# A change to a kernel

A Trainium2 kernel in raw Bass. Each change is traced through the code before it is run; then its result is given, and at the end why.

## The inputs

From the reference program:

~~~python
kernel_name = 'mk_sandwich_d1_jaxref_r4_3a0c24'
~~~

The reference program's inputs, by name, type and shape:

~~~text
L0_attn_x: float32 [16, 1024, 256]
L0_attn_Wq: float32 [256, 256]
L0_attn_Wk: float32 [256, 256]
L0_attn_Wv: float32 [256, 256]
L0_attn_Wo: float32 [256, 256]
L0_attn_lambda_q1: float32 [8]
L0_attn_lambda_k1: float32 [8]
L0_attn_lambda_q2: float32 [8]
L0_attn_lambda_k2: float32 [8]
L0_attn_subln_g: float32 [16]
L0_ffn_gate_w: float32 [32, 256]
L0_ffn_gate_b: float32 [32]
L0_ffn_w1: float32 [32, 257, 1024]
L0_ffn_w2: float32 [32, 1025, 256]
~~~

## The kernel

This version passes the check below. Parts that the changes do not touch are left out, as marked.

~~~python
import math
from contextlib import ExitStack
import numpy as np
import concourse.bass as bass
from concourse import mybir
F32 = mybir.dt.float32
BF16 = mybir.dt.bfloat16
ALU = mybir.AluOpType
ACT = mybir.ActivationFunctionType
AX = mybir.AxisListType
P = 128
S, D = 1024, 256
HEADS, HD = 16, 8
QKH = 2 * HEADS
VD = 2 * HD
EXPERTS, HIDDEN, TOPK = 32, 1024, 8
TILES = S // P
KC = D // P
HALF = S // 2
# ... lines 20 to 22 left out
QUAD = 4
# ... lines 24 to 26 left out
SCALE = HD ** -0.5
EPS = 1e-5
# ... lines 29 to 47 left out
def hinted(nc, eng, first, end, slot=None):
    head = {} if slot is None else {eng.engine: slot}
    return nc.Fori(first, end, engines=(eng.engine,), hint_back_edge=True, head_slot=head)
class Build:
    def __init__(self, nc, io, batches, ctx):
        self.nc, self.io, self.B = nc, io, batches
        def shared(name, shape):
            return ctx.enter_context(nc.sbuf_tensor(name, shape, F32))
# ... lines 56 to 60 left out
        def scratch(name, shape, dtype):
            return nc.dram_tensor(name, shape, dtype).ap()
# ... lines 63 to 68 left out
        self.x1_scr = scratch("x1", (b * S, D), F32)
        self.pick_scr = scratch("picked", (b * EXPERTS, S), F32)
        self.o_scr = scratch("expert_out", (b * EXPERTS, D), F32)
    def project(self):
        nc, io, B = self.nc, self.io, self.B
        CHUNKS = 2 * KC
        RING = CHUNKS
        pairs = B // 2
        with ExitStack() as ctx:
            def sb(name, shape, dt=F32):
                return ctx.enter_context(nc.sbuf_tensor("pr_" + name, shape, dt))
            def sem(name):
                return ctx.enter_context(nc.semaphore("pr_" + name))
# ... lines 82 to 85 left out
            eps, minus_half, zeros = sb("eps", [P, TILES]), sb("minus_half", [P, TILES]), sb("zeros", [P, TILES])
            x_in = sb("x_in", [P, 2, TILES, D])
            stats, mean_var = sb("stats", [P, TILES, 6]), sb("mean_var", [P, TILES, 2])
            var, rstd = sb("var", [P, TILES]), sb("rstd", [P, TILES])
            shift, bias = sb("shift", [P, TILES]), sb("bias", [P, TILES])
# ... lines 91 to 96 left out
            ps_t = ctx.enter_context(nc.psum_tensor("pr_ps_t", [P, 2, HALF], F32))
            ps_q = ctx.enter_context(nc.psum_tensor("pr_ps_q", [P, 2, S], F32))
            ps_v = ctx.enter_context(nc.psum_tensor("pr_ps_v", [P, 2, 2 * D], F32))
            const_loaded, later_loaded, pool_set = sem("const_loaded"), sem("later_loaded"), sem("pool_set")
            ones_set, stacks_loaded = sem("ones_set"), sem("stacks_loaded")
            x_loaded = [sem("x_loaded0"), sem("x_loaded1")]
            var_done, rstd_done, xn_ready = sem("var_done"), sem("rstd_done"), sem("xn_ready")
# ... lines 104 to 110 left out
            dve_step, pool_step, passed = sem("dve_step"), sem("pool_step"), sem("passed")
# ... lines 112 to 128 left out
            def _(sp):
# ... lines 130 to 154 left out
                def batch(n, u, more):
                    if more:
                        load(n + 3, 1 - u)
                    for ch in range(CHUNKS):
                        scr = self.q_scr if ch < KC else self.k_scr
                        sp.wait_ge(part3_done, CHUNKS * n + ch + 1 + 2)
                        dst = scr[bass.ds(n * QKH, QKH)]
# ... lines 162 to 186 left out
            def _(pool):
# ... lines 188 to 194 left out
                def scale(m):
                    pool.wait_ge(var_done, m + 1)
                    nc.gpsimd.tensor_tensor(var[:], mean_var[:, :, 1], eps[:], ALU.add).then_inc(pool_step, 1)
                    pool.wait_ge(pool_step, 3 * m + 1)
                    if not (isinstance(m, int) and m == 0):
                        pool.wait_ge(xn_ready, m)
                    nc.gpsimd.tensor_tensor(rstd[:], var[:], minus_half[:], ALU.pow).then_inc(pool_step, 1)
                    pool.wait_ge(pool_step, 3 * m + 2)
                    nc.gpsimd.tensor_tensor(shift[:], mean_var[:, :, 0], rstd[:], ALU.mult).then_inc(pool_step, 1)
                    pool.wait_ge(pool_step, 3 * m + 3)
                    nc.gpsimd.tensor_tensor(bias[:], zeros[:], shift[:], ALU.subtract).then_inc(rstd_done, 1)
                def add(c, ch):
# ... lines 207 to 232 left out
            def _(act):
# ... lines 234 to 239 left out
                def normalise(m, u):
# ... lines 241 to 243 left out
                    for t in range(TILES):
                        last = nc.scalar.activation(xn[:, t], x_in[:, u, t], ACT.Identity, bias=bias[:, t:t + 1],
                                                    scale=rstd[:, t:t + 1])
# ... lines 247 to 287 left out
            def _(dve):
# ... lines 289 to 291 left out
                def statistics(m, i, u):
                    dve.wait_ge(x_loaded[u], 16 * (i + 1))
                    if not (isinstance(m, int) and m == 0):
                        dve.wait_ge(var_done, m)
                    for t in range(TILES):
                        last = nc.vector.bn_stats(stats[:, t], x_in[:, u, t])
                    last.then_inc(dve_step, 1)
                    dve.wait_ge(dve_step, m + 1)
                    if not (isinstance(m, int) and m == 0):
                        dve.wait_ge(rstd_done, m)
                    dve.sem_inc(passed, 1)
                    for t in range(TILES):
                        last = nc.vector.bn_aggr(mean_var[:, t], stats[:, t])
                    last.then_inc(var_done, 1)
# ... lines 306 to 310 left out
                def slot(n, i, u, ch, has, more, more2):
# ... lines 312 to 315 left out
                    first, second = (from_odd[:, 0], from_odd[:, 1]) if ch % 2 else (rotated[:, ch // 2, 0],
# ... lines 317 to 337 left out
            def _(pe):
                pe.sem_inc(v_done, 8)
                pe.wait_ge(const_loaded, 16 * CONSTS)
                def transposes(m, banks):
                    pe.wait_ge(xn_ready, m + 1)
                    for j in banks:
                        pe.wait_ge(t_copied, 4 * m + j - 1 + 2)
                        for t in range(4):
                            last = nc.tensor.transpose(ps_t[:, j % 2, t * P:(t + 1) * P],
                                                       xn[:, 4 * (j // KC) + t, (j % KC) * P:(j % KC + 1) * P], ident[:])
                        last.then_inc(t_done, 1)
                def slot(n, i, u, ch, has, more, more2):
# ... lines 350 to 354 left out
                    for half in range(2):
                        for k in range(KC):
                            last = nc.tensor.matmul(
# ... lines 358 to 363 left out
                    for j in range(2):
                        t = 2 * ch + j
                        for k in range(KC):
                            last = nc.tensor.matmul(
# ... lines 368 to 372 left out
    def attend(self):
        nc, io, B = self.nc, self.io, self.B
        quads = B * QKH // QUAD
        BUFS = STACK_BUFS
# ... lines 377 to 384 left out
        TRIES = QUAD * TILES
        SIDE = TRIES // 2
        BLK = 32
        BLOCKS = HALF // BLK
        loops = quads // BUFS - 1
        PE_HEAD, ACT_HEAD, DVE_HEAD = 200, 144, 192
        with ExitStack() as ctx:
            def sb(name, shape, dt=F32):
                return ctx.enter_context(nc.sbuf_tensor("at_" + name, shape, dt))
            def sem(name):
                return ctx.enter_context(nc.semaphore("at_" + name))
# ... lines 396 to 399 left out
            zeros, negated, rest = sb("zeros", [P, BLK]), sb("negated", [P, BLK]), sb("rest", [P, BLK])
# ... lines 401 to 403 left out
            second, both = sb("second", [P, BLOCKS, VD]), sb("both", [P, BLOCKS])
# ... lines 405 to 407 left out
            sixteen_eps, minus_half = sb("sixteen_eps", [P, BLOCKS]), sb("minus_half", [P, BLOCKS])
# ... lines 409 to 412 left out
            ps_m = ctx.enter_context(nc.psum_tensor("at_ps_m", [P, 2, S], F32))
            ps_o = ctx.enter_context(nc.psum_tensor("at_ps_o", [P, HALF], F32))
# ... lines 415 to 423 left out
            max_stored, attn_done, out_done = sem("max_stored"), sem("attn_done"), sem("out_done")
# ... lines 425 to 430 left out
            passed = sem("passed")
# ... lines 432 to 578 left out
            def _(act):
                act.wait_ge(lam_dots, 1)
                nc.scalar.activation(lam_exp[:], lam_dot[:], ACT.Exp).then_inc(lam_exps, 1)
                act.sem_inc(exp_done, SLOTS)
                act.sem_inc(sums_read, 1)
                def exponentials(n, u, first, end):
                    for j in range(first, end):
# ... lines 586 to 588 left out
                        nc.scalar.activation(e[:, j % E_BUFS], ps_e[:, bank(u, j)], ACT.Exp,
                                             scale=SCALE).then_inc(exp_done, 1)
                def copy_sums(n, c):
                    act.wait_ge(sums_done, GROUPS * n + TILES * (c + 1) + E_GROUPS)
                    act.wait_ge(crossed_done, 2 * n + 2)
                    nc.scalar.copy(sums[:, c], ps_o[:]).then_inc(sums_read, 1)
# ... lines 595 to 608 left out
            def _(dve):
                nc.vector.memset(largest[:], 0.0).then_inc(largest_set, 1)
                dve.wait_ge(largest_set, 1)
                dve.sem_inc(max_done, 2)
                for u in range(2):
                    dve.sem_inc(out_stored[u], 16 * QUAD)
                def maximum(m, u, j):
                    dve.wait_ge(tries_done, TRIES * m + j + 1)
                    nc.vector.reduce_max(largest[:, u % 2, j // SIDE, j % SIDE:j % SIDE + 1], ps_m[:, j % 2], AX.X).then_inc(max_done, 1)
                def turn_maxima(m, u, c):
                    dve.wait_ge(max_done, TRIES * m + SIDE * (c + 1) + 2)
# ... lines 620 to 625 left out
                def turn_out(n, u):
                    dve.wait_ge(attn_done, n + 1)
                    dve.wait_ge(out_stored[u % 2], 16 * QUAD * ((n + 2 - u % 2) // 2))
                    nc.vector.transpose(out[:, u % 2], attn_t[:].rearrange("p b s v -> p (b s v)")).then_inc(out_done, 1)
# ... lines 630 to 647 left out
                for j in range(2):
                    last = nc.vector.tensor_tensor(lam_prod[:, j], lam_in[:, 2 * j], lam_in[:, 2 * j + 1], ALU.mult)
                last.then_inc(lam_step, 1)
                dve.wait_ge(lam_step, 1)
                nc.vector.reduce_sum(lam_dot[:], lam_prod[:], AX.X).then_inc(lam_dots, 1)
                dve.wait_ge(lam_exps, 1)
                nc.vector.tensor_scalar(neg_lam[:], lam_exp[:, 1:2], lam_exp[:, 0:1], -LAMBDA_INIT, ALU.subtract,
                                        ALU.add).then_inc(lam_done, 1)
# ... lines 656 to 668 left out
            def _(pe):
                pe.sem_inc(sums_done, E_GROUPS)
                for u in range(BUFS):
                    pe.sem_inc(stacks_loaded[u], 16 * STACK_DMAS)
                def score(n, u, j):
                    c, kt, pair, half = j // 32, j // QUAD % TILES, j // 2 % 2, j % 2
# ... lines 675 to 680 left out
                def weighted_sums(i, u, g, columns):
# ... lines 682 to 689 left out
                    first = (0 if c else VD * TILES) + kt
                    for tile in range(QUAD):
                        last = nc.tensor.matmul(
# ... lines 693 to 696 left out
                    if columns.stop == HALF:
                        last.then_inc(sums_done, 1)
                def attempt(m, u, j, half):
# ... lines 700 to 703 left out
                    last = nc.tensor.matmul(ps_m[:, j % 2, half * HALF:(half + 1) * HALF],
# ... lines 705 to 707 left out
                    if half == 1:
                        last.then_inc(tries_done, 1)
# ... lines 710 to 746 left out
    def route(self):
        nc, io, B = self.nc, self.io, self.B
        merged_t = self.merged_t
        TURN = 4
        ROWS = PAIR * EXPERTS
        turns = B // TURN
        BANKS = TILES // 2
        SIDE = TILES // 2
        TRANSPOSES, MERGES = 4, 3
        TURN_USES = TURN * TRANSPOSES + 2 * MERGES
        with ExitStack() as ctx:
            def sb(name, shape, dt=F32):
                return ctx.enter_context(nc.sbuf_tensor("ro_" + name, shape, dt))
            def sem(name):
                return ctx.enter_context(nc.semaphore("ro_" + name))
            ident, wo_in, gain, gate_w, gate_b = self.ident, self.wo_in, self.gain, self.gate_w, self.gate_b
            wo = sb("wo", [P, KC, D])
            eps, minus_half, zeros = sb("eps", [P, TILES]), sb("minus_half", [P, TILES]), sb("zeros", [P, TILES])
# ... lines 765 to 771 left out
            x1 = sb("x1", [P, 2, TILES, D])
# ... lines 773 to 775 left out
            others, picked = sb("others", [ROWS, S]), sb("picked", [ROWS, 2, S])
# ... lines 777 to 781 left out
            ps_t = ctx.enter_context(nc.psum_tensor("ro_ps_t", [P, 2, HALF], F32))
            ps_l = ctx.enter_context(nc.psum_tensor("ro_ps_l", [P, S], F32))
            pool_set, wo_done, first_loaded = sem("pool_set"), sem("wo_done"), sem("first_loaded")
            attn_loaded, x_loaded = [sem("attn_loaded0"), sem("attn_loaded1")], [sem("x_loaded0"), sem("x_loaded1")]
            y_done, y_var_done, y_rstd_done = sem("y_done"), sem("y_var_done"), sem("y_rstd_done")
            z_done, x1_done, x_var_done, x_rstd_done = sem("z_done"), sem("x1_done"), sem("x_var_done"), sem("x_rstd_done")
# ... lines 788 to 793 left out
            passed, pe_passed = sem("passed"), sem("pe_passed")
# ... lines 795 to 815 left out
            def _(sp):
                for u in range(2):
                    sp.dma_start(attn[:, u], self.attn_scr[u * D:(u + 1) * D].rearrange("(k p) s -> p k s", p=P)).then_inc(
                        attn_loaded[u], 16)
                    sp.dma_start(x_in[:, u], x[u]).then_inc(x_loaded[u], 16)
                def one(i, u, y, norm, turn, gate, more=True):
                    n = TURN * i + u
                    if y and more:
                        sp.wait_ge(y_done, BANKS * (n + 1))
                        sp.dma_start(attn[:, u % 2], self.attn_scr[bass.ds((n + 2) * D, D)].rearrange(
                            "(k p) s -> p k s", p=P)).then_inc(attn_loaded[u % 2], 16)
                    if gate and u % 2 == 1:
                        q = 2 * i - 2 + u // 2
                        sp.wait_ge(picked_done, q + 1)
                        sp.dma_start(self.pick_scr[bass.ds(ROWS * q, ROWS)], picked[:, u // 2]).then_inc(
                            picked_stored[u // 2], 16)
                    if y:
                        sp.wait_ge(x1_done, 2 * (n + 1))
                        sp.dma_start(self.x1_scr[bass.ds(n * S, S)].rearrange("(t p) d -> p t d", p=P), x1[:, u % 2]).then_inc(
                            x1_stored[u % 2], 16)
                    if y and more:
                        sp.dma_start(x_in[:, u % 2], x[bass.ds(n + 2, 1)].rearrange("o p t d -> (o p) t d")).then_inc(
                            x_loaded[u % 2], 16)
                def weights_for_experts(j):
                    sp.dma_start(self.w1_first[:, j], io["w1"][j, 0:D, :].rearrange("(k p) h -> p k h", p=P)).then_inc(
                        first_loaded, 16)
                    sp.dma_start(self.w2_first[:, j], io["w2"][j, 0:HIDDEN, :].rearrange("(k p) d -> p k d", p=P)).then_inc(
# ... lines 843 to 853 left out
                for u in range(TURN):
                    one(turns, u, False, u < 1, u < 2, True)
# ... lines 856 to 860 left out
            def _(pool):
                nc.gpsimd.memset(eps[:], EPS).then_inc(pool_set, 1)
                nc.gpsimd.memset(minus_half[:], -0.5).then_inc(pool_set, 1)
                nc.gpsimd.memset(zeros[:], 0.0).then_inc(pool_set, 1)
                nc.gpsimd.memset(merged_t[:], 0.0).then_inc(pool_set, 1)
                pool.wait_ge(pool_set, 4)
                for u in range(2):
                    pool.sem_inc(x1_stored[u], 16)
                def one(i, u, y, norm, turn, gate):
                    n = TURN * i + u
                    steps = 7 * n - 1 if norm else 0
                    def scale(side, links):
                        tiles = slice(side * SIDE, (side + 1) * SIDE)
                        pool.wait_ge(y_var_done, 2 * n + side + 1)
                        nc.gpsimd.tensor_tensor(y_var[:, tiles], y_mv[:, tiles, 1], eps[:, tiles], ALU.add).then_inc(pool_step, 1)
                        pool.wait_ge(pool_step, links + 1)
                        nc.gpsimd.tensor_tensor(y_rstd[:, tiles], y_var[:, tiles], minus_half[:, tiles], ALU.pow).then_inc(
                            pool_step, 1)
                        pool.wait_ge(pool_step, links + 2)
                        nc.gpsimd.tensor_tensor(y_shift[:, tiles], y_mv[:, tiles, 0], y_rstd[:, tiles], ALU.mult).then_inc(
                            pool_step, 1)
                        pool.wait_ge(pool_step, links + 3)
                        nc.gpsimd.tensor_tensor(y_bias[:, tiles], zeros[:, tiles], y_shift[:, tiles], ALU.subtract).then_inc(
                            y_rstd_done, 1)
                    if y:
                        scale(0, steps)
                        steps = steps + 3
                    if norm:
                        pool.wait_ge(x_var_done, n)
                        nc.gpsimd.tensor_tensor(x_var[:], x_mv[:, :, 1], eps[:], ALU.add).then_inc(pool_step, 1)
                        pool.wait_ge(pool_step, steps + 1)
                        nc.gpsimd.tensor_tensor(x_rstd[:], x_var[:], minus_half[:], ALU.pow).then_inc(x_rstd_done, 1)
                        steps = steps + 1
                    if y:
                        scale(1, steps)
                        pool.wait_ge(x_loaded[u % 2], 16 * (2 * i + u // 2 + 1))
                        for side in range(2):
                            tiles = slice(side * SIDE, (side + 1) * SIDE)
                            pool.wait_ge(z_done, 2 * n + side + 1 + 2)
                            nc.gpsimd.tensor_tensor(x1[:, u % 2, tiles], x1[:, u % 2, tiles], x_in[:, u % 2, tiles],
                                                    ALU.add).then_inc(x1_done, 1)
                rounds(pool, one)
            @block.scalar
            def _(act):
                act.wait_ge(pool_set, 4)
                act.sem_inc(t_copied, 2)
                act.sem_inc(z_done, 2)
                def one(i, u, y, norm, turn, gate):
# ... lines 909 to 912 left out
                    def norm_y(side):
                        act.wait_ge(y_rstd_done, 2 * n + side + 1)
                        for t in range(side * SIDE, (side + 1) * SIDE):
                            out = nc.scalar.activation(x1[:, u % 2, t], ps_y[:, t], ACT.Identity, bias=y_bias[:, t:t + 1],
                                                       scale=y_rstd[:, t:t + 1])
                        out.then_inc(z_done, 1)
# ... lines 919 to 921 left out
                    if turn:
                        if not (isinstance(i, int) and i == 0):
# ... lines 924 to 933 left out
                    if merge:
                        act.wait_ge(t_done, use + end + 2)
                        nc.scalar.copy(merged[:], ps_t[0:ROWS, bank(i, u, end + 1), 0:D]).then_inc(t_copied, 1)
                        act.wait_ge(t_done, use + end + 3)
                        nc.scalar.copy(merged_t[:, :, :, bass.ds(PAIR * q, PAIR)],
                                       ps_t[:, bank(i, u, end + 2), 0:KC * ROWS].rearrange(
                                           "p (k b e) -> p k e b", k=KC, b=PAIR)).then_inc(t_copied, 1)
                    if gate and u % 2 == 0:
                        act.wait_ge(max_done, q + 1)
                        nc.scalar.activation(weights[:], logits[:], ACT.Exp, bias=neg_max[:], accum_out=total[:]).then_inc(
# ... lines 944 to 946 left out
            def _(dve):
                nc.vector.tensor_scalar(wo[:].rearrange("p k n -> p (k n)"), wo_in[:].rearrange("p k n -> p (k n)"),
                                        gain[:], math.sqrt(VD) * (1.0 - LAMBDA_INIT), ALU.mult, ALU.mult).then_inc(wo_done, 1)
                for j in range(2):
                    dve.sem_inc(picked_stored[j], 16)
                def one(i, u, y, norm, turn, gate):
# ... lines 953 to 955 left out
                    def y_statistics(side):
                        for bank in range(side * BANKS // 2, (side + 1) * BANKS // 2):
                            dve.wait_ge(y_done, BANKS * n + bank + 1)
                            for t in (2 * bank, 2 * bank + 1):
                                out = nc.vector.bn_stats(y_stats[:, t], ps_y[:, t])
                        out.then_inc(y_step, 1)
                        dve.wait_ge(y_step, 2 * n + side + 1)
                        dve.sem_inc(passed, 1)
                        for t in range(side * SIDE, (side + 1) * SIDE):
                            out = nc.vector.bn_aggr(y_mv[:, t], y_stats[:, t])
# ... lines 966 to 968 left out
                    if gate and u % 2 == 1:
# ... lines 970 to 977 left out
                        nc.vector.scalar_tensor_tensor(out=picked[:, u // 2], in0=others[:], scalar=inv_total[:],
                                                       in1=weights[:], op0=ALU.mult, op1=ALU.mult).then_inc(picked_done, 1)
                    if norm:
                        for side in range(2):
                            dve.wait_ge(x1_done, 2 * (n - 1) + side + 1)
                            for t in range(side * SIDE, (side + 1) * SIDE):
                                out = nc.vector.bn_stats(x_stats[:, t], x1[:, b, t])
                        out.then_inc(x_step, 1)
                        dve.wait_ge(x_step, n)
                        dve.sem_inc(passed, 1)
                        for t in range(TILES):
                            out = nc.vector.bn_aggr(x_mv[:, t], x_stats[:, t])
# ... lines 990 to 992 left out
                    if gate and u % 2 == 0:
                        dve.wait_ge(logits_done, q + 1)
                        nc.vector.tensor_scalar(logits[:], ps_l[0:ROWS], gate_b[:], None, ALU.add).then_inc(logits_read, 1)
                        dve.wait_ge(logits_read, q + 1)
                        dve.sem_inc(passed, 1)
                        nc.vector.max(out=top[:], in_=logits[:]).then_inc(gate_step, 1)
                        dve.wait_ge(gate_step, 4 * q + 1)
                        nc.vector.tensor_scalar(neg_max[:], top[:, 0:1], -1.0, None, ALU.mult).then_inc(max_done, 1)
                    if norm:
# ... lines 1002 to 1004 left out
                        for t in range(TILES):
                            out = nc.vector.tensor_scalar(xn[:, (u - 1) % TURN, t], x1[:, b, t], x_mv[:, t, 0:1],
                                                          x_rstd[:, t:t + 1], ALU.subtract, ALU.mult)
# ... lines 1008 to 1010 left out
            def _(pe):
                pe.wait_ge(wo_done, 1)
                def one(i, u, y, norm, turn, gate):
# ... lines 1014 to 1018 left out
                    def project(banks):
                        for bank in banks:
                            pe.wait_ge(z_done, 2 * n + bank // 2 + 1)
# ... lines 1022 to 1025 left out
                            out.then_inc(y_done, 1)
# ... lines 1027 to 1029 left out
                    if turn:
                        pe.wait_ge(xn_done, n - 1)
                        for j in range(TRANSPOSES):
                            pe.wait_ge(t_copied, use + j + 1)
                            for t in range(SIDE):
                                out = nc.tensor.transpose(ring[j][:, t * P:(t + 1) * P],
                                                          xn[:, (u - 2) % TURN, SIDE * (j // KC) + t, (j % KC) * P:(j % KC + 1) * P],
                                                          ident[:])
                            out.then_inc(t_done, 1)
                    if merge:
                        pe.wait_ge(picked_done, q + 1)
                        pe.wait_ge(t_copied, use + end + 1)
                        pe.sem_inc(pe_passed, 1)
                        for t in range(TILES):
                            out = nc.tensor.transpose(ring[end][:, t * ROWS:(t + 1) * ROWS],
                                                      picked[:, (u - 1) // 2, t * P:(t + 1) * P], ident[0:ROWS, 0:ROWS])
                        out.then_inc(t_done, 1)
                    if turn and u % 2 == 1:
                        pe.wait_ge(t_copied, use + TRANSPOSES + 2)
                        if not (isinstance(i, int) and i == 0):
                            pe.wait_ge(logits_read, 2 * i - 1 + u // 2)
                        for half in range(2):
                            for k in range(KC):
                                for j in range(PAIR):
                                    out = nc.tensor.matmul(
                                        ps_l[j * EXPERTS:(j + 1) * EXPERTS, half * HALF:(half + 1) * HALF], gate_w[:, k],
                                        xn_t[:, j, k, half * HALF:(half + 1) * HALF], start=(k == 0), stop=(k == KC - 1),
                                        tile_position=(0, 32 * j))
                        out.then_inc(logits_done, 1)
                    if merge:
                        pe.wait_ge(t_copied, use + end + 1 + 2)
                        for t in range(TILES):
                            for j in range(PAIR):
                                out = nc.tensor.matmul(ring[end + 1][j * EXPERTS:(j + 1) * EXPERTS, 0:D],
                                                       picked_t[:, t, j * EXPERTS:(j + 1) * EXPERTS],
# ... lines 1065 to 1067 left out
                    if merge:
                        pe.wait_ge(t_copied, use + end + 2 + 2)
                        pe.sem_inc(pe_passed, 1)
                        for k in range(KC):
                            out = nc.tensor.transpose(ring[end + 2][:, k * ROWS:(k + 1) * ROWS], merged[:, k * P:(k + 1) * P],
                                                      ident[0:ROWS, 0:ROWS])
                        out.then_inc(t_done, 1)
                rounds(pe, one)
    def experts(self):
        nc, io, B = self.nc, self.io, self.B
        merged_t = self.merged_t
        quads = EXPERTS // 4
        JC = HIDDEN // P
        with ExitStack() as ctx:
            def sb(name, shape, dt=F32):
                return ctx.enter_context(nc.sbuf_tensor("ex_" + name, shape, dt))
            def sem(name):
                return ctx.enter_context(nc.semaphore("ex_" + name))
            ident, one_hot, b1, b2 = self.ident, self.one_hot, self.b1, self.b2
            w1 = [self.w1_first, sb("w1_second", [P, 4, KC, HIDDEN])]
# ... lines 1088 to 1094 stand in the diff
            x1_loaded = sem("x1_loaded")
            w1_loaded, w2_loaded = [sem("w1_loaded0"), sem("w1_loaded1")], [sem("w2_loaded0"), sem("w2_loaded1")]
# ... lines 1097 to 1102 stand in the diff
                def load(q, u):
                    sp.wait_ge(h_done, q - 1 + 2)
                    for j in range(4):
                        sp.dma_start(w1[u][:, j], io["w1"][bass.ds(4 * q + j, 1), 0:D, :].rearrange(
                            "o (k p) h -> (o p) k h", p=P)).then_inc(w1_loaded[u], 16)
                    sp.wait_ge(o_done, q - 1 + 2)
                    for j in range(4):
                        sp.dma_start(w2[u][:, j], io["w2"][bass.ds(4 * q + j, 1), 0:HIDDEN, :].rearrange(
                            "o (k p) d -> (o p) k d", p=P)).then_inc(w2_loaded[u], 16)
                load(1, 1)
                with hinted(nc, sp, 1, quads // 2) as i:
# ... lines 1114 to 1120 stand in the diff
            def _(pool):
                with hinted(nc, pool, 0, quads // 2) as i:
                    for u in range(2):
                        q = 2 * i + u
                        pool.wait_ge(o_done, q - 1 + 2)
                        nc.gpsimd.tensor_copy(tokens[:, u], merged_t[:, :, bass.ds(4 * q, 4), :]).then_inc(staged, 1)
                        nc.gpsimd.tensor_copy(own[:, u], one_hot[:, bass.ds(4 * q, 4), :]).then_inc(staged, 1)
            @block.scalar
            def _(act):
                for u in range(2):
                    act.sem_inc(stored[u], 64)
                out_rows = self.o_scr.rearrange("(b e) d -> e b d", e=EXPERTS)
                with hinted(nc, act, 0, quads // 2) as i:
                    for u in range(2):
                        q = 2 * i + u
                        act.wait_ge(h_done, q + 1 + 2)
                        act.wait_ge(t_done, q + 1)
                        nc.scalar.activation(hidden[:], ps_h[:], ACT.Gelu).then_inc(gelu_done, 1)
                        act.wait_ge(o_copied, q + 1 + 1)
                        for j in range(4):
                            act.dma_start(out_rows[bass.ds(4 * q + j, 1)].rearrange("o b d -> (o b) d"),
                                          out[32 * j:32 * j + B, u]).then_inc(stored[u], 16)
                for u in range(2):
                    act.wait_ge(stored[u], 64 * (quads // 2) + 64)
            @block.vector
            def _(dve):
                dve.sem_inc(o_copied, 1)
                with hinted(nc, dve, 0, quads // 2) as i:
                    for u in range(2):
                        q = 2 * i + u
                        dve.wait_ge(t_done, q + 1 + 1)
                        dve.wait_ge(o_done, q + 2)
# ... lines 1153 to 1159 stand in the diff
                pe.sem_inc(o_done, 2)
                pe.sem_inc(t_done, 1)
                pe.sem_inc(w1_loaded[0], 64)
                pe.sem_inc(w2_loaded[0], 64)
                with hinted(nc, pe, 0, quads // 2) as i:
                    for u in range(2):
                        q = 2 * i + u
                        pe.wait_ge(staged, 2 * (q + 1))
                        pe.wait_ge(w1_loaded[u], 64 * (i + 1))
                        for half in range(2):
                            cols = slice(half * HALF, (half + 1) * HALF)
                            for k in range(KC + 1):
                                for j in range(4):
                                    out_j = ps_h[32 * j:32 * j + 32, cols]
                                    if k < KC:
                                        last = nc.tensor.matmul(out_j, tokens[:, u, k, j], w1[u][:, j, k, cols],
                                                                start=(k == 0), stop=False, tile_position=(0, 32 * j))
                                    else:
                                        last = nc.tensor.matmul(out_j, own[:, u, j], b1[:, cols], start=False, stop=True,
                                                                tile_position=(0, 32 * j))
                        last.then_inc(h_done, 1)
                        pe.wait_ge(gelu_done, q + 1)
                        for k in range(JC):
                            last = nc.tensor.transpose(ps_t[:, k], hidden[:, k * P:(k + 1) * P], ident[:])
                        last.then_inc(t_done, 1)
                        pe.wait_ge(t_copied, q + 1)
                        pe.wait_ge(w2_loaded[u], 64 * (i + 1))
                        pe.wait_ge(o_copied, q + 1)
                        for k in range(JC + 1):
                            for j in range(4):
                                out_j = ps_o[32 * j:32 * j + 32, 0:D]
                                if k < JC:
                                    last = nc.tensor.matmul(out_j, hidden_t[:, k, 32 * j:32 * j + 32], w2[u][:, j, k],
                                                            start=(k == 0), stop=False, tile_position=(0, 32 * j))
                                else:
                                    last = nc.tensor.matmul(out_j, own[:, u, j], b2[:], start=False, stop=True,
                                                            tile_position=(0, 32 * j))
                        last.then_inc(o_done, 1)
    def scatter(self):
        nc, io, B = self.nc, self.io, self.B
        BUFS = 4
        RING = 4
        SIDE = TILES // 2
        with ExitStack() as ctx:
            def sb(name, shape, dt=F32):
# ... lines 1205 to 1253 stand in the diff
                if turns > 1:
                    with hinted(nc, sp, 0, turns - 1) as i:
                        for u in range(BUFS):
                            store(BUFS * i + u, u)
                            load(BUFS * (i + 1) + u, u)
                            load_x1(BUFS * (i + 1) + u, u)
                for u in range(BUFS):
                    store(B - BUFS + u, u)
                for u in range(BUFS):
# ... lines 1263 to 1298 stand in the diff
                    for k in range(UNITS):
# ... lines 1300 to 1346 stand in the diff
        b = Build(nc, io, batches, ctx)
        with (nc.sbuf_tensor("q_stack", [P, STACK_BUFS, 2, 2, S], BF16) as b.q_stack,
              nc.sbuf_tensor("k_stack", [P, STACK_BUFS, 2, 2, S], BF16) as b.k_stack):
            b.project()
            b.attend()
        with (nc.sbuf_tensor("merged_t", [P, KC, EXPERTS, 32], F32) as b.merged_t,
              nc.sbuf_tensor("w1_first", [P, 4, KC, HIDDEN], F32) as b.w1_first,
              nc.sbuf_tensor("w2_first", [P, 4, HIDDEN // P, D], F32) as b.w2_first):
            b.route()
            with nc.sbuf_tensor("x1_ring", [P, 4, TILES, D], F32) as b.x1_ring:
                b.experts()
                b.scatter()
def constants():
    pos = np.arange(S, dtype=np.float32)[:, None]
    freq = np.float32(1.0) / np.float32(THETA) ** (np.float32(2.0) * np.arange(HD // 2, dtype=np.float32) / np.float32(HD))
    angle = (pos * freq).astype(np.float64)
    cos, sin = np.cos(angle).T, np.sin(angle).T
    return {
# ... lines 1365 to 1367 left out
        "one_hot": np.repeat(np.eye(EXPERTS, dtype=np.float32)[:, :, None], 32, axis=2),
# ... lines 1369 to 1373 left out
def kernel(**inputs):
# ... lines 1375 to 1377 left out
    for short in ("Wq", "Wk"):
        heads = arrays[short].reshape(D, QKH, HALF_HD, 2)
        arrays[short] = np.ascontiguousarray(heads.transpose(0, 3, 1, 2).reshape(D, D))
# ... lines 1381 to 1383 left out
    io = {name: nc.dram_tensor(f"in_{name}", a.shape, mybir.dt.from_np(a.dtype), kind="ExternalInput").ap()
          for name, a in arrays.items()}
    batches = arrays["x"].shape[0]
    io["out"] = nc.dram_tensor("out", (batches, S, D), F32, kind="ExternalOutput").ap()
    build(nc, io, batches)
    result = run_bass_kernel_spmd(nc, [{f"in_{name}": a for name, a in arrays.items()}], core_ids=[0])
    return result.results[0]["out"]
~~~

## The check

Each version is built for the chip and then run in the instruction-level simulator with its race detector on. The run must end, and the outputs must be finite and agree with the reference within bounds. A version can fail by a data race, a semaphore race, a deadlock, NaN or inf, wrong values, a read of memory that it has not written, or a refusal by the build. The simulator fills memory that was never written with NaN and refuses most reads of bytes that still belong to an earlier tile.

## Change 1, to the kernel above

~~~diff
--- before.py
+++ after.py
@@ -1088,7 +1088,7 @@
             w2 = [self.w2_first, sb("w2_second", [P, 4, JC, D])]
             tokens, own = sb("tokens", [P, 2, KC, 4, 32]), sb("own", [EXPERTS, 2, 4, 32])
             hidden, hidden_t = sb("hidden", [P, HIDDEN]), sb("hidden_t", [P, JC, P])
-            out = sb("out", [P, 2, D])
+            out, row_sum = sb("out", [P, 2, D]), sb("row_sum", [P, 1])
             ps_h = ctx.enter_context(nc.psum_tensor("ex_ps_h", [P, HIDDEN], F32))
             ps_t = ctx.enter_context(nc.psum_tensor("ex_ps_t", [P, JC, P], F32))
             ps_o = ctx.enter_context(nc.psum_tensor("ex_ps_o", [P, HALF], F32))
@@ -1097,6 +1097,7 @@
             staged, h_done, gelu_done, t_done, t_copied = (sem("staged"), sem("h_done"), sem("gelu_done"), sem("t_done"),
                                                            sem("t_copied"))
             o_done, o_copied, stored = sem("o_done"), sem("o_copied"), [sem("stored0"), sem("stored1")]
+            sum_done = sem("sum_done")
             block = ctx.enter_context(nc.Block())
             @block.sync
             def _(sp):
@@ -1114,7 +1115,7 @@
                     for u in range(2):
                         load(2 * i + u, u)
                 for n in range(4):
-                    sp.dma_start(self.x1_ring[:, n], self.x1_scr[n * S:(n + 1) * S].rearrange("(t p) d -> p t d", p=P)).then_inc(
+                    sp.dma_start(self.x1_ring[:, n], self.x1_scr[n * S:(n + 1) * S].rearrange("(p t) d -> p t d", p=P)).then_inc(
                         x1_loaded, 16)
                 sp.wait_ge(x1_loaded, 64)
             @block.gpsimd
@@ -1153,7 +1154,10 @@
                         nc.vector.tensor_copy(hidden_t[:], ps_t[:]).then_inc(t_copied, 1)
                         dve.wait_ge(o_done, q + 1 + 2)
                         dve.wait_ge(stored[u], 64 * i + 64)
-                        nc.vector.tensor_copy(out[:, u], ps_o[:, 0:D]).then_inc(o_copied, 1)
+                        nc.vector.reduce_sum(row_sum[:], ps_o[:, 0:D], AX.X).then_inc(sum_done, 1)
+                        dve.wait_ge(sum_done, q + 1)
+                        nc.vector.scalar_tensor_tensor(out=out[:, u], in0=row_sum[:].to_broadcast([P, D]), scalar=-1.0 / D,
+                                                       in1=ps_o[:, 0:D], op0=ALU.mult, op1=ALU.add).then_inc(o_copied, 1)
             @block.tensor
             def _(pe):
                 pe.sem_inc(h_done, 2)
@@ -1205,49 +1209,37 @@
                 return ctx.enter_context(nc.sbuf_tensor("sc_" + name, shape, dt))
             def sem(name):
                 return ctx.enter_context(nc.semaphore("sc_" + name))
-            eps, minus_half, zeros = sb("eps", [P, SIDE]), sb("minus_half", [P, SIDE]), sb("zeros", [P, SIDE])
-            picked, expert_out = sb("picked", [P, BUFS, S]), sb("expert_out", [P, BUFS, D])
+            minus_half, zeros = sb("minus_half", [P, SIDE]), sb("zeros", [P, 1])
+            picked, expert_out = sb("picked", [EXPERTS, BUFS, S]), sb("expert_out", [EXPERTS, BUFS, D])
             x1 = self.x1_ring
-            stats, mean_var = sb("stats", [P, SIDE, 6]), sb("mean_var", [P, RING, SIDE, 2])
-            var, rstd = sb("var", [P, SIDE]), sb("rstd", [P, RING, SIDE])
-            shift, bias = sb("shift", [P, SIDE]), sb("bias", [P, RING, SIDE])
+            stats, mean_var = sb("stats", [P, 2, SIDE, 6]), sb("mean_var", [P, 2, SIDE, 2])
+            var, rstd = sb("var", [P, 2, SIDE]), sb("rstd", [P, RING, SIDE])
             out = sb("out", [P, BUFS, TILES, D])
             ps = ctx.enter_context(nc.psum_tensor("sc_ps", [P, RING, SIDE, D], F32))
-            pool_set, cleared = sem("pool_set"), [sem("cleared0"), sem("cleared1")]
+            pool_set = sem("pool_set")
             loaded = [sem(f"loaded{u}") for u in range(BUFS)]
             x1_loaded = [sem(f"x1_loaded{u}") for u in range(BUFS)]
-            y_done, var_done, rstd_done, z_done = sem("y_done"), sem("var_done"), sem("rstd_done"), sem("z_done")
-            out_done = [sem("out_done0"), sem("out_done1")]
+            y_done, stats_done, mean_done, var_done = sem("y_done"), sem("stats_done"), sem("mean_done"), sem("var_done")
+            rstd_done, z_done, added, applied = sem("rstd_done"), sem("z_done"), sem("added"), sem("applied")
             stored = [sem(f"stored{u}") for u in range(BUFS)]
-            dve_step, pool_step, passed = sem("dve_step"), sem("pool_step"), sem("passed")
-            dst = io["out"].rearrange("b (t p) d -> b p t d", p=P)
+            sp_passed, pool_passed, pe_passed, act_passed, dve_passed = sem("sp_passed"), sem("pool_passed"), sem("pe_passed"), sem("act_passed"), sem("dve_passed")
+            dst = io["out"].rearrange("b (p t) d -> b p t d", p=P)
             turns = B // BUFS
             UNITS = 2 * BUFS
-            LEAD = 2
+            LAST = SIDE - 1
             block = ctx.enter_context(nc.Block())
-            def ahead(eng, first, second):
-                for k in range(LEAD):
-                    first(k, k)
-                if turns > 1:
-                    with hinted(nc, eng, 0, turns - 1) as i:
-                        for k in range(UNITS):
-                            first(UNITS * i + k + LEAD, (k + LEAD) % UNITS)
-                            second(i, k)
-                for k in range(UNITS):
-                    if k + LEAD < UNITS:
-                        first(UNITS * (turns - 1) + k + LEAD, k + LEAD)
-                    second(turns - 1, k)
             @block.sync
             def _(sp):
                 def load(n, u):
-                    sp.dma_start(picked[0:EXPERTS, u], self.pick_scr[bass.ds(n * EXPERTS, EXPERTS)]).then_inc(loaded[u], 16)
-                    sp.dma_start(expert_out[0:EXPERTS, u], self.o_scr[bass.ds(n * EXPERTS, EXPERTS)]).then_inc(loaded[u], 16)
+                    sp.dma_start(picked[:, u], self.pick_scr[bass.ds(n * EXPERTS, EXPERTS)]).then_inc(loaded[u], 16)
+                    sp.dma_start(expert_out[:, u], self.o_scr[bass.ds(n * EXPERTS, EXPERTS)]).then_inc(loaded[u], 16)
                 def load_x1(n, u):
-                    sp.dma_start(x1[:, u], self.x1_scr[bass.ds(n * S, S)].rearrange("(t p) d -> p t d", p=P)).then_inc(
+                    sp.dma_start(x1[:, u], self.x1_scr[bass.ds(n * S, S)].rearrange("(p t) d -> p t d", p=P)).then_inc(
                         x1_loaded[u], 16)
                 def store(n, u):
-                    for half in range(2):
-                        sp.wait_ge(out_done[half], 2 * (n + 1))
+                    sp.wait_ge(added, 2 * (n + 1))
+                    sp.sem_inc(sp_passed, 1)
+                    sp.wait_ge(applied, 2 * (n + 1) + RING)
                     sp.dma_start(dst[bass.ds(n, 1)].rearrange("o p t d -> (o p) t d"), out[:, u]).then_inc(stored[u], 16)
                 for u in range(BUFS):
                     load(u, u)
@@ -1263,36 +1255,36 @@
                     sp.wait_ge(stored[u], 16 * (turns + 1))
             @block.gpsimd
             def _(pool):
-                nc.gpsimd.memset(eps[:], EPS).then_inc(pool_set, 1)
                 nc.gpsimd.memset(minus_half[:], -0.5).then_inc(pool_set, 1)
                 nc.gpsimd.memset(zeros[:], 0.0).then_inc(pool_set, 1)
-                pool.wait_ge(pool_set, 3)
-                nc.gpsimd.memset(expert_out[P // 2:P], 0.0).then_inc(cleared[1], 1)
-                nc.gpsimd.memset(picked[P // 2:P], 0.0).then_inc(cleared[1], 1)
-                pool.wait_ge(cleared[1], 2)
+                pool.wait_ge(pool_set, 2)
+                for u in range(BUFS):
+                    pool.sem_inc(x1_loaded[u], 16)
                 def scale(m, k):
-                    r = k % RING
                     pool.wait_ge(var_done, m + 1)
-                    nc.gpsimd.tensor_tensor(var[:], mean_var[:, r, :, 1], eps[:], ALU.add).then_inc(pool_step, 1)
-                    pool.wait_ge(pool_step, 3 * m + 1)
-                    nc.gpsimd.tensor_tensor(rstd[:, r], var[:], minus_half[:], ALU.pow).then_inc(pool_step, 1)
-                    pool.wait_ge(pool_step, 3 * m + 2)
-                    nc.gpsimd.tensor_tensor(shift[:], mean_var[:, r, :, 0], rstd[:, r], ALU.mult).then_inc(pool_step, 1)
-                    pool.wait_ge(pool_step, 3 * m + 3)
-                    nc.gpsimd.tensor_tensor(bias[:, r], zeros[:], shift[:], ALU.subtract).then_inc(rstd_done, 1)
-                def residual(i, k):
-                    m, u, t = UNITS * i + k, k // 2, k % 2 * SIDE
-                    if k % 2 == 0:
-                        pool.wait_ge(x1_loaded[u], 16 * (i + 1))
+                    nc.gpsimd.tensor_tensor(rstd[:, k % RING], var[:, k % 2], minus_half[:], ALU.pow).then_inc(rstd_done, 1)
+                def residual(m, i, k):
+                    u, t0 = k // 2, k % 2 * SIDE
+                    pool.wait_ge(x1_loaded[u], 16 * (i + 1))
+                    pool.sem_inc(pool_passed, 1)
                     pool.wait_ge(z_done, m + 1 + RING)
-                    nc.gpsimd.tensor_tensor(out[:, u, t], out[:, u, t], x1[:, u, t], ALU.add).then_inc(
-                        out_done[0], 1)
-                ahead(pool, scale, residual)
+                    tiles = slice(t0, t0 + LAST)
+                    nc.gpsimd.tensor_tensor(out[:, u, tiles], out[:, u, tiles], x1[:, u, tiles], ALU.add).then_inc(added, 1)
+                def unit(i, k, first=False):
+                    m = UNITS * i + k
+                    scale(m, k)
+                    if not first:
+                        residual(m - 1, i - (k == 0), (k - 1) % UNITS)
+                for k in range(UNITS):
+                    unit(0, k, k == 0)
+                if turns > 1:
+                    with hinted(nc, pool, 1, turns) as i:
+                        for k in range(UNITS):
+                            unit(i, k)
+                residual(UNITS * turns - 1, turns - 1, UNITS - 1)
             @block.scalar
             def _(act):
-                act.sem_inc(z_done, RING)
-                for u in range(BUFS):
-                    act.sem_inc(x1_loaded[u], 16)
+                act.wait_ge(pool_set, 2)
                 for u in range(BUFS):
                     act.sem_inc(stored[u], 16)
                 with hinted(nc, act, 0, turns) as i:
@@ -1300,47 +1292,75 @@
                         m, u, t0 = UNITS * i + k, k // 2, k % 2 * SIDE
                         act.wait_ge(rstd_done, m + 1)
                         if k % 2 == 0:
+                            act.sem_inc(act_passed, 1)
                             act.wait_ge(stored[u], 16 * i + 16)
-                        for t in range(SIDE):
+                        for t in range(LAST):
                             last = nc.scalar.activation(out[:, u, t0 + t], ps[:, k % RING, t], ACT.Identity,
-                                                        bias=bias[:, k % RING, t:t + 1], scale=rstd[:, k % RING, t:t + 1])
+                                                        bias=zeros[:], scale=rstd[:, k % RING, t:t + 1])
                         last.then_inc(z_done, 1)
             @block.vector
             def _(dve):
-                nc.vector.memset(expert_out[EXPERTS:P // 2], 0.0).then_inc(cleared[0], 1)
-                nc.vector.memset(picked[EXPERTS:P // 2], 0.0).then_inc(cleared[0], 1)
-                def statistics(m, k):
-                    if not (isinstance(m, int) and m == 0):
-                        dve.wait_ge(var_done, m)
+                def statistics(m, k, tiles):
+                    for t in tiles:
+                        dve.wait_ge(y_done, SIDE * m + t + 2 - t % 2)
+                        last = nc.vector.bn_stats(stats[:, k % 2, t], ps[:, k % RING, t])
+                    if tiles[-1] == LAST:
+                        last.then_inc(stats_done, 1)
+                def mean(m, k):
+                    dve.wait_ge(stats_done, m + 1)
+                    dve.sem_inc(dve_passed, 1)
                     for t in range(SIDE):
-                        dve.wait_ge(y_done, SIDE * m + t + 2 - t % 2)
-                        last = nc.vector.bn_stats(stats[:, t], ps[:, k % RING, t])
-                    last.then_inc(dve_step, 1)
-                    dve.wait_ge(dve_step, m + 1)
-                    dve.sem_inc(passed, 1)
-                    for t in range(SIDE):
-                        last = nc.vector.bn_aggr(mean_var[:, k % RING, t], stats[:, t])
-                    last.then_inc(var_done, 1)
-                def residual(i, k):
-                    m, u, t = UNITS * i + k, k // 2, k % 2 * SIDE + 1
-                    if k % 2 == 0:
-                        dve.wait_ge(x1_loaded[u], 16 * (i + 1))
+                        last = nc.vector.bn_aggr(mean_var[:, k % 2, t], stats[:, k % 2, t])
+                    last.then_inc(mean_done, 1)
+                def variance(m, k):
+                    dve.wait_ge(mean_done, m + 1)
+                    nc.vector.tensor_scalar(var[:, k % 2], mean_var[:, k % 2, :, 1], EPS, None, ALU.add).then_inc(var_done, 1)
+                def apply(m, i, k):
+                    u, t = k // 2, k % 2 * SIDE + LAST
                     dve.wait_ge(z_done, m + 1 + RING)
-                    nc.vector.tensor_tensor(out[:, u, t:t + 3], out[:, u, t:t + 3], x1[:, u, t:t + 3], ALU.add).then_inc(
-                        out_done[1], 1)
-                ahead(dve, statistics, residual)
+                    dve.sem_inc(dve_passed, 1)
+                    dve.wait_ge(x1_loaded[u], 16 * (i + 1))
+                    dve.sem_inc(dve_passed, 1)
+                    dve.wait_ge(stored[u], 16 * i + 16)
+                    nc.vector.scalar_tensor_tensor(out=out[:, u, t], in0=ps[:, k % RING, LAST],
+                                                   scalar=rstd[:, k % RING, LAST:LAST + 1], in1=x1[:, u, t],
+                                                   op0=ALU.mult, op1=ALU.add).then_inc(applied, 1)
+                def unit(i, k, before=2):
+                    m = UNITS * i + k
+                    if before > 0:
+                        mean(m - 1, k - 1)
+                    statistics(m, k, (0, 1))
+                    if before > 0:
+                        variance(m - 1, k - 1)
+                    statistics(m, k, (2, 3))
+                    if before > 1:
+                        apply(m - 2, i - (k < 2), (k - 2) % UNITS)
+                for k in range(UNITS):
+                    unit(0, k, k)
+                if turns > 1:
+                    with hinted(nc, dve, 1, turns) as i:
+                        for k in range(UNITS):
+                            unit(i, k)
+                m = UNITS * turns - 1
+                mean(m, UNITS - 1)
+                apply(m - 1, turns - 1, UNITS - 2)
+                variance(m, UNITS - 1)
+                apply(m, turns - 1, UNITS - 1)
             @block.tensor
             def _(pe):
-                for j in range(2):
-                    pe.wait_ge(cleared[j], 2)
+                pe.sem_inc(z_done, RING)
+                pe.sem_inc(applied, RING)
                 with hinted(nc, pe, 0, turns) as i:
                     for k in range(UNITS):
                         m, u, t0 = UNITS * i + k, k // 2, k % 2 * SIDE
                         if k % 2 == 0:
                             pe.wait_ge(loaded[u], 32 * (i + 1))
                         pe.wait_ge(z_done, m + 1)
+                        pe.sem_inc(pe_passed, 1)
+                        pe.wait_ge(applied, m + 1)
                         for t in range(SIDE):
-                            nc.tensor.matmul(ps[:, k % RING, t], picked[:, u, (t0 + t) * P:(t0 + t + 1) * P],
+                            nc.tensor.matmul(ps[:, k % RING, t],
+                                             picked[:, u].rearrange("e (p t) -> e t p", t=TILES)[:, t0 + t],
                                              expert_out[:, u], start=True, stop=True).then_inc(y_done, 1)
 def build(nc, io, batches):
     with ExitStack() as ctx:
~~~

### Trace

1. The hunks in order.
 - `experts`: `row_sum` [P,1] is new.
 - `experts`: semaphore `sum_done` is new.
 - `experts`: the prefetch into `x1_ring` changes from "(t p) d" to "(p t) d".
 - `experts`: the copy of `ps_o` becomes `reduce_sum`, a wait and a `scalar_tensor_tensor`.
 - `scatter` buffers: `eps`, `shift`, `bias` go; `picked` and `expert_out` shrink to 32 partitions; `stats`, `mean_var`, `var` get two slots.
 - `scatter` SP: `load_x1` and `dst` use "(p t)"; `store` waits on `added` and `applied`.
 - `scatter` Pool: only `pow` and the residual of three tiles remain.
 - ACT: three tiles with `bias=zeros[:]`.
 - DVE: statistics, mean, variance and `apply` of tile 3.
 - PE: K=32, strided `picked`, waits on `z_done` and `applied`.

2. Expert subtraction. `reduce_sum(row_sum[:], ps_o[:, 0:D], AX.X)` reads all 128 partitions; the four j matmuls write 32 partitions each, so all are written. `dve.wait_ge(sum_done, q + 1)` stands before the read of `row_sum`. The Trainium skill, on VectorE, says the pipeline drain does not make a same-engine read-after-write safe; that wait is what does. The result is row_sum·(−1/D) + ps_o, the row minus its mean, after `b2` was added by the matmul of `own`. Only `in1` lies in PSUM, which keeps the limit of one PSUM tensor input per VectorE instruction.

3. Does trip q overwrite `row_sum` while the previous `scalar_tensor_tensor` reads it? DVE waits `o_done, q + 1 + 2`. PE issues those matmuls after `pe.wait_ge(o_copied, q + 1)`; with the initial 1 that means q finished copies. For q=1 it needs o_copied 2, the finish of trip 0. The same line protects `ps_o` against both new reads. Closed.

4. Is the result still a LayerNorm? Scatter forms y = Σ picked·expert_out. Each expert row has mean zero over D, so y has mean zero up to rounding, and `y * rstd` equals (y − mean)·rstd. `bn_aggr` still gives the variance, EPS is added in `variance`, and Pool raises it to −0.5. Dropping `bias` is sound.

5. Token layout. `x1_scr` rows are natural: route stores row t·128+p from `x1[p, t]`. Under "(p t)" partition p, tile t holds token 8p+t. The stationary operand `rearrange("e (p t) -> e t p", t=TILES)[:, t0 + t]` picks columns 8p+t, 128 of them with step 8 along the free dimension. `dst` writes 8p+t. The prefetch and `load_x1` agree with it. Token 9 is p=1, t=1 in all four places.

6. Zero padding removed. The waits on `cleared` go with the memsets. `picked` and `expert_out` now have 32 partitions, filled entirely by the two loads, and PE waits `loaded[u], 32 * (i + 1)`. K=32 from partition 0 contracts only written rows. No unwritten read.

7. PE ring. `ps` holds 4 units of 4·256·4 = 4 KiB, two banks each, all eight banks. PE posts 4 on `z_done` and on `applied` itself. At m=0 both waits for 1 close on those. At m=4 both need 5: one ACT unit and one `apply`, unit 0. At general m, units up to m−4 are finished by ACT and by DVE. Could `applied` reach 1 from a DVE increment first? `apply(0)` needs z_done 5, which includes ACT work on PE's matmuls, issued after PE's own increments. No.

8. Banks within a unit. `bn_stats` waits y_done 4m+2 for tiles 0, 1 and 4m+4 for 2, 3, so a bank is full before it is read. ACT reads tiles 0..2 after `rstd_done`, hence after all statistics. Tile 3 shares a bank with tile 2; `apply` waits `z_done, m + 1 + RING`, after ACT's last read. No collision.

9. DVE slots, for wrap-around.
 - `stats[m%2]`: last reader `mean(m-2)` in unit m−1; `variance(m-2)` waits mean_done m−1 before unit m's writes.
 - `mean_var[m%2]`: `mean(m)` writes in unit m+1; last reader `variance(m-2)`. `apply(m-2)` at the end of unit m waits ACT unit m−2, which waited rstd, which waited var_done. Closed.
 - `var[m%2]`: `variance(m)` in unit m+1 overwrites what Pool `scale(m-2)` read; the same `apply(m-2)` wait covers it. For m=2 that is `apply(0)` in unit 2. For the last unit, `apply(m - 1)` precedes `variance(m)`.
 - `mean(m-1, -1)` at k=0 uses −1%2 = 1, the slot of unit 7.

10. `rstd[k % RING]`: Pool overwrites unit m−4's values, which ACT and `apply` read. `scale(m)` follows var_done m+1, from y_done of m, from PE after z_done and `applied` m+1. Both readers are complete.

11. Does anything wait on itself? DVE unit 2 applies unit 0: it needs ACT 0, Pool `scale(0)`, and `variance(0)` from unit 1. Pool order is scale(0), scale(1), residual(0), scale(2). Residual(0) needs only ACT 0. A middle trip, m=8 (i=1, k=0): `apply(6, i-1, 6)` waits x1_loaded[3] 16, posted by Pool. ACT unit 8 needs stored[0] 32, hence store(0), which needs added 2 and applied 6: units 0 and 1, long done. PE unit 8 needs loaded[0] 64, issued after the same store. At the end DVE runs mean, apply(m−1), variance, apply(m); Pool's `scale(m)` precedes residual(m−1), then residual(m). No cycle.

12. `out` and `x1`. Pool handles tiles 0..2 and 4..6, DVE 3 and 7; the regions are disjoint and complete. DVE waits `stored[u], 16 * i + 16` before writing. The store needs 2(n+1) of `added` and that plus 4 of `applied`, so both halves of both units. `load_x1` comes after it, so its x1 readers are finished.

13. Semaphore ambiguity. `x1_loaded[u]` gets 16 from Pool, then 16 per load. The next load follows `applied` and `added`, hence both engines' waits for the current value. `stored[u]` gets 16 from ACT before any z_done, and its next store follows `apply`. No wait can be met by a different set.

14. ACT waits `pool_set` 2 before using `zeros`; Pool waits it before `minus_half`. `i - (k < 2)` subtracts 0 or 1. Growth in `experts` is 4 bytes per partition, and `scatter` shrinks. `to_broadcast` is a stride-0 read along the free dimension.

15. The riskiest access is the overwrite of `var[:, k % 2]` with no direct wait on Pool. It is closed by `dve.wait_ge(z_done, m + 1 + RING)` in the earlier `apply`. No fault remains; the forecast is a pass, with the remaining doubt on operand forms in the builder.

Verdict before the run: it passes the check (chance of passing: 88 in 100).

### Result

The version passed the check. It also gave the right result on a Trainium2 chip.

## Why change 1 passed

A near version failed with a data race:

~~~text
PsumBankConflict: PSUM bank conflict (core 0): DVE READ(sc_ps) and the earlier PE WRITE(sc_ps) both use PSUM bank 0, partitions 0-31, and nothing orders them: the earlier instruction is PE instruction #33842 and engine DVE is only synchronized with PE instructions through #33841.
Prior Instruction I-13257 :  PE Matmult out=[dt.float32@sc_ps_set+256:[[4096, 128], [1, 256]]] in=[dt.float32@sc_expert_out_set:[[1024, 32], [1, 256]], dt.float32@sc_picked_set+1:[[4096, 32], [8, 128]]] start_tensor_calc=True stop_tensor_calc=True tile_size=(32, 128) tile_position=(0, 0)  update:S[sc_y_done]++1
[cut]
~~~

From that version to this one:

~~~diff
--- before.py
+++ after.py
@@ -1303,5 +1303,5 @@
                 def statistics(m, k, tiles):
                     for t in tiles:
-                        dve.wait_ge(y_done, SIDE * m + t + 1)
+                        dve.wait_ge(y_done, SIDE * m + t + 2 - t % 2)
                         last = nc.vector.bn_stats(stats[:, k % 2, t], ps[:, k % RING, t])
                     if tiles[-1] == LAST:
@@ -1318,5 +1318,5 @@
                 def apply(m, i, k):
                     u, t = k // 2, k % 2 * SIDE + LAST
-                    dve.wait_ge(rstd_done, m + 1)
+                    dve.wait_ge(z_done, m + 1 + RING)
                     dve.sem_inc(dve_passed, 1)
                     dve.wait_ge(x1_loaded[u], 16 * (i + 1))
~~~

The rule is a skill page's: two engines may not use one PSUM bank and 32-partition quadrant at once, even at different addresses. Each tile `ps[:, k % RING, t]` holds 256 fp32, 1 KiB, so tiles 0 and 1 share a 2 KiB bank, and tiles 2 and 3 share the next.

The easiest place to break is `bn_stats` on an even tile, while PE still writes its odd neighbour. `dve.wait_ge(y_done, SIDE * m + t + 2 - t % 2)` asks 4m+2 for tiles 0 and 1 and 4m+4 for tiles 2 and 3, so both matmuls of a bank are complete first.

The near version asked `SIDE * m + t + 1`, that is 4m+1 for tile 0. Its message fits: PE instruction #33842 writes `sc_ps_set+256`, tile 1 in bank 0, and DVE is synchronized only through #33841. The printed part does not name the DVE instruction, but only the `bn_stats` of tile 0, which asks 4m+1, leaves DVE synchronized through tile 0's matmul and no further. The kernel before the change had the same pairwise wait.

Before PE refills a ring entry, `z_done` and `applied` must each reach m+1, so ACT and DVE have finished unit m−4. `apply` waits for ACT through `z_done, m + 1 + RING` before it reads tile 3, whose bank ACT shares through tile 2. The near version's `apply` waited only `rstd_done, m + 1`, a second gap that this message does not report.

The chip run also gave the right result.

The trace in hindsight. The forecast was right. Step 8 decided it: it names the waits 4m+2 and 4m+4, which the near version did not ask for tiles 0 and 2, and the `z_done` wait of `apply`, which it also lacked.

Step 1, "only `pow` and the residual of three tiles remain", is false: Pool also keeps the memsets of `minus_half` and `zeros` and gains `pool.sem_inc(x1_loaded[u], 16)`.

Step 11, "Residual(0) needs only ACT 0", is false: it also waits `x1_loaded[u]` at 16, which Pool posts itself.

Step 13, "before any z_done", is false: `pe.sem_inc(z_done, RING)` posts 4 with no order against ACT. What holds is that ACT's own increments come later, and `apply(0)` needs 5.

The pass settles the doubt on operand forms in step 15.

To carry over. When statistics on a multi-tile PSUM ring are rewritten, work out which tiles share a 2 KiB bank, and check that each reader waits for every writer of that bank rather than only for its own tile.
